# A change to a kernel

A Trainium2 kernel in raw Bass. Each change is traced through the code before it is run; then its result is given, and at the end why.

## The inputs

From the reference program:

~~~python
kernel_name = 'mk_lm_tower_d1_tok_ids512_r4_99c064'
~~~

The reference program's inputs, by name, type and shape:

~~~text
x: int32 [4, 512]
L0_tok_W: float32 [128, 50257]
L0_attn_A: float32 [128, 128]
L0_attn_B: float32 [128, 128]
L0_attn_C: float32 [128, 128]
L0_attn_Wg: float32 [128, 128]
L0_attn_bg: float32 [128]
L0_attn_Wo: float32 [128, 128]
L0_attn_bo: float32 [128]
L0_ffn_gate_w: float32 [8, 128]
L0_ffn_w1: float32 [8, 512, 128]
L0_ffn_w2: float32 [8, 128, 512]
L0_ffn_w3: float32 [8, 512, 128]
L0_ffn_sw1: float32 [512, 128]
L0_ffn_sw2: float32 [128, 512]
~~~

## The kernel

This version passes the check below. Parts that the changes do not touch are left out, as marked.

~~~python
from contextlib import ExitStack
import numpy as np
import concourse.bass as bass
from concourse import mybir
P = 128
BATCH, SEQ = 4, 512
EXPERTS, INNER = 8, 512
CHUNK = 16
CHUNKS = SEQ // CHUNK
# ... lines 10 to 37 stand in the diff
TOL = 2.0 ** -18
F32 = mybir.dt.float32
I32 = mybir.dt.int32
F16 = mybir.dt.float16
ALU = mybir.AluOpType
ACT = mybir.ActivationFunctionType
# ... lines 44 to 49 stand in the diff
    c[:, C_IDENT:C_IDENT + P] = np.eye(P)
    c[:, C_RANK:C_RANK + P] = -(j[:, None] >= j[None, :]).astype(np.float32)
    c[:, C_ONES:C_ONES + P] = 1.0
    c[:, C_REV:C_REV + P] = np.tile(EXPERTS - np.arange(EXPERTS), TILES)
    c[:, C_CARRY:C_CARRY + P] = np.tile(np.arange(TILES) > 0, EXPERTS)
# ... lines 55 to 65 stand in the diff
        def sem(name):
            return ctx.enter_context(nc.semaphore(name))
        bank = [ctx.enter_context(nc.psum_tensor(f"bank{i}", [P, 512], F32)) for i in range(8)]
# ... lines 69 to 74 stand in the diff
        bo_sb = sb("bo_sb", [P, P])
        gate_sb = sb("gate_sb", [P, EXPERTS])
        w1_hl, w3_hl = (sb(n, [P, 2, EXPERTS * INNER], F16) for n in ("w1_hl", "w3_hl"))
        w2_hl = sb("w2_hl", [P, EXPERTS * IC, 2, P], F16)
        sw1_hl, sw2_hl = (sb(n, [P, 2, INNER], F16) for n in ("sw1_hl", "sw2_hl"))
# ... lines 80 to 90 left out
        w1_sb = sb("w1_sb", [P, EXPERTS * INNER])
# ... lines 92 to 97 left out
        at, bt, ct, wgt, wot, c_nat = (sq_sb[:, i, :] for i in range(6))
# ... lines 99 to 102 left out
        rstd = sb("rstd", [P, TILES])
        norm_rows = sb("norm_rows", [P, 4, P])
# ... lines 105 to 113 stand in the diff
        wgc = sb("wgc", [P, P])
        gate_t = sb("gate_t", [P, 2, PC])
        gated = sb("gated", [P, 2, PC])
        attn_out = sb("attn_out", [P, TILES, P])
        stats2 = sb("stats2", [P, TILES, 6])
        meanvar2 = sb("meanvar2", [P, TILES, 2])
# ... lines 120 to 126 stand in the diff
        top = sb("top", [P, TILES])
        is_top = sb("is_top", [P, ET])
        rev_top = sb("rev_top", [P, ET])
        first_rev = sb("first_rev", [P, TILES])
        onehot = sb("onehot", [P, ET])
        upto = sb("upto", [P, ET])
        place = sb("place", [P, ET])
# ... lines 134 to 139 left out
        slot_f = sb("slot_f", [P, TILES])
        slot_i = sb("slot_i", [P, TILES], I32)
        past = sb("past", [1, BLOCKS * EXPERTS])
# ... lines 143 to 151 stand in the diff
        xblk_t = sb("xblk_t", [P, 2, 2 * P], F16)
        silu, prod = (w3_sb[:, i * 2 * INNER:(i + 1) * 2 * INNER].rearrange("i (u j) -> i u j", u=2) for i in range(2))
# ... lines 154 to 161 stand in the diff
        max_ready, max_turned, diag_ready, max_spread, scales_ready, ident16_ready = (
# ... lines 163 to 169 stand in the diff
        norm_turned, x_ready, pads_zero = sem("norm_turned"), sem("x_ready"), sem("pads_zero")
        pre_ready, state_ready = sem("pre_ready"), sem("state_ready")
        close_ready, close_turned, agree_ready = sem("close_ready"), sem("close_turned"), sem("agree_ready")
        seq_pre, seq_state, seq_kept = sem("seq_pre"), sem("seq_state"), sem("seq_kept")
        bg_ready, resid_ready = sem("bg_ready"), sem("resid_ready")
        wgc_done, wgc_ready, c_done, wg_done, tanh_ready, gated_ready, wo_done, attn_ready = (
            sem(n) for n in ("wgc_done", "wgc_ready", "c_done", "wg_done", "tanh_ready", "gated_ready", "wo_done",
                             "attn_ready"))
# ... lines 178 to 203 stand in the diff
                body(k, k % RING, k, BLOCKS)
            with eng.Fori(0, (hi - lo) // RING) as m:
                for v in range(RING):
                    body(m * RING + (lo + v), v, None, BLOCKS)
            for is_few, end in ((0, BLOCKS), (1, FEW)):
# ... lines 209 to 216 stand in the diff
        def part(j):
            width = EXPERTS * INNER // PARTS
            return slice(j % PARTS * width, (j % PARTS + 1) * width)
        def ts4(n):
# ... lines 221 to 245 stand in the diff
            for j in range(3 * PARTS):
                if 1 + j < PAIRS:
# ... lines 248 to 276 stand in the diff
                    for t in pair_tiles(n):
                        pool.indirect_dma_start(out=emb_rows[:, t, :], out_offset=None, in_=emb,
                                                in_offset=bass.IndirectOffsetOnAxis(ap=tok_sb[:, t:t + 1], axis=0),
# ... lines 280 to 287 left out
            pool.wait_ge(norm_ready, TILES)
            for g in range(GROUPS):
# ... lines 290 to 297 stand in the diff
                    pool.wait_ge(var2_ready, s + 1)
                    pool.tensor_tensor(rstd2[:, ts], vareps2[:, ts], cst[:, C_POW:C_POW + 2], ALU.pow
                                       ).then_inc(rstd2_ready, 1)
                if s >= 1:
                    n = s - 1
                    ts = slice(2 * n, 2 * n + 2)
# ... lines 304 to 346 stand in the diff
            pe.matmul(bank[4][:, 0:P], c_nat, wgt, start=True, stop=True).then_inc(wgc_done, 1)
            def turn_pair(n):
                if n >= 2:
                    pe.wait_ge(x_ready, n - 1)
                for i in range(2):
                    pe.wait_ge(norm_ready, 2 * n + i + 1)
                    mm = pe.transpose(bank[2 + n % 2][:, i * P:(i + 1) * P], norm_rows[:, n % 2 * 2 + i, :], ident)
                mm.then_inc(norm_turned, 1)
            turn_pair(0)
            pe.wait_ge(pads_zero, 1)
            for i in range(STEPS):
                if i < CHUNK and i % PPP == 0:
# ... lines 359 to 367 stand in the diff
                    turn_pair(i // PPP + 1)
                if i == MAX_STEP:
# ... lines 370 to 375 left out
                if i == STEPS - 3:
                    pe.wait_ge(close_ready, 1)
                    pe.transpose(bank[2][0:1, 0:P], close_row[:, 0:1], ident).then_inc(close_turned, 1)
# ... lines 379 to 381 left out
            with pe.If(ok == 0):
                pe.wait_ge(state_ready, 1 + STEPS)
# ... lines 384 to 390 stand in the diff
            pe.wait_ge(wgc_ready, 1)
            pe.wait_ge(ident16_ready, 1)
            pe.wait_ge(sh_split, 3)
            pe.wait_ge(state_ready, 1 + STEPS)
            def kept(n):
                return states[:, MAIN + n * PC:MAIN + (n + 1) * PC]
            def gate(n):
                if n >= 2:
                    pe.wait_ge(tanh_ready, n - 1)
                pe.matmul(bank[2 + n % 2][:, 0:PC], wgc[:], kept(n), start=True, stop=True).then_inc(wg_done, 1)
# ... lines 401 to 410 stand in the diff
            for s in range(PAIRS + 5):
                if s < PAIRS:
# ... lines 413 to 415 left out
                    pe.matmul(bank[n % 2][:, 0:PC], ct, kept(n), start=True, stop=True).then_inc(c_done, 1)
                if s + 1 < PAIRS:
                    gate(s + 1)
                if 0 <= s - 1 < PAIRS:
# ... lines 420 to 423 left out
                    for i in range(2):
                        mm = pe.matmul(bank[4 + n % 2][:, i * P:(i + 1) * P], gated[:, n % 2, i * P:(i + 1) * P], wot,
                                       start=True, stop=True)
                    mm.then_inc(wo_done, 1)
                if 0 <= s - 4 < PAIRS:
# ... lines 429 to 432 left out
                    for h in range(2):
                        for i in range(2):
                            mm = pe.transpose(bank[6][:].bitcast(F16)[:, (2 * h + i) * P:(2 * h + i + 1) * P],
                                              rows[:, 2 * n + i, h * P:(h + 1) * P], ident16[:])
                    mm.then_inc(rows_turned, 1)
                if 0 <= s - 5 < PAIRS:
                    n = s - 5
                    pe.wait_ge(xffn_ready, n + 1)
                    for t in range(2 * n, 2 * n + 2):
                        for h in range(2):
                            mm = pe.matmul(bank[7][:, t * 2 * EXPERTS:(t + 1) * 2 * EXPERTS],
# ... lines 444 to 451 left out
            def down(m):
                g, t = divmod(m, 4)
                if t == 0:
                    pe.wait_ge(act_low, (g + 1) * IC)
                    if g >= 2:
                        pe.wait_ge(base_ready, g - 1)
                for i in range(IC):
                    for j, (a, b) in enumerate(halves):
                        mm = pe.matmul(bank[2 + g % 2][:, t * P:(t + 1) * P],
                                       (act_hi, act_lo)[a][:, g, i, t * P:(t + 1) * P],
                                       sw2_hl[:, b, i * P:(i + 1) * P],
# ... lines 463 to 479 stand in the diff
            def turn_block(k, v, static):
                pe.wait_ge(xblk_in[v], ring_count(k, v))
                if static is None or static >= 1:
                    pe.wait_ge(xt_ready, k)
                for h in range(2):
                    mm = pe.transpose(bank[5][:].bitcast(F16)[:, h * P:(h + 1) * P], xblk[:, v, h * P:(h + 1) * P],
                                      ident16[:])
                mm.then_inc(blk_turned, 1)
# ... lines 488 to 490 left out
            def step(k, v, static, end):
                live = lambda d: static is None or 0 <= static - d < end
                u = v % 2
                if live(0):
                    e = pe.snap(expert_of[v], min_val=0, max_val=EXPERTS - 1)
                    pe.wait_ge(xt_ready, k + 1)
                    if static == 1:
                        pe.wait_ge(base_ready, GROUPS)
                    if static is None or static >= 2:
                        pe.wait_ge(prod_ready, k - 1)
                    for w_hl, hb in ((w1_hl, bank[u]), (w3_hl, bank[2 + u])):
                        w = w_hl[:].rearrange("d h c -> d (h c)")
                        for j, (a, b) in enumerate(halves):
                            mm = pe.matmul(hb[:], xblk_t[:, u, b * P:(b + 1) * P],
                                           w[:, bass.ds(e * INNER + a * EXPERTS * INNER, INNER)],
                                           start=(j == 0), stop=(j == 2))
                        mm.then_inc(h_done, 1)
                if live(-1):
                    load_expert(k + 1, (v + 1) % RING)
                    turn_block(k + 1, (v + 1) % RING, None if static is None else static + 1)
                if live(1):
                    pe.wait_ge(prod_ready, k)
                    if static is None or static >= 3:
                        pe.wait_ge(prod_low, k - 2)
                    for i in range(IC):
                        mm = pe.transpose(turned[1 - u][:, i * P:(i + 1) * P], prod[:, 1 - u, i * P:(i + 1) * P], ident)
                    mm.then_inc(prod_turned, 1)
                if live(2):
                    e2 = pe.snap(expert_of[(v - 2) % RING], min_val=0, max_val=EXPERTS - 1)
                    pe.wait_ge(prod_low, k - 1)
                    if static is None or static >= 3:
                        pe.wait_ge(outb_ready, k - 2)
                    w = w2_hl[:].rearrange("i c h d -> i (c h d)")
                    for i in range(IC):
                        at_i = e2 * (2 * INNER) + 2 * i * P
                        for a, width in ((0, 2 * P), (1, P)) if i == 0 else ((1, P), (0, 2 * P)):
                            mm = pe.matmul(bank[6][:, 0:width], (prod_hi, prod_lo)[a][:, u, i * P:(i + 1) * P],
                                           w[:, bass.ds(at_i, width)],
                                           start=(i == 0 and a == 0), stop=(i == IC - 1 and a == 0))
                    mm.then_inc(y_done, 1)
# ... lines 531 to 534 left out
        def _(act):
            for i in range(STEPS):
# ... lines 537 to 540 left out
                if 0 <= j < 2 * EXPERTS:
# ... lines 542 to 547 left out
                    else:
                        act.activation(w2_hl[:, e * IC:(e + 1) * IC, 0, :],
                                       w2_sb[:, cols].rearrange("i (c d) -> i c d", d=P), ACT.Copy, scale=scale[:, 2:3]).then_inc(w_high, 1)
# ... lines 551 to 553 left out
            with act.If(ok == 0):
                with act.Fori(0, CHUNKS) as c:
                    for p in range(CHUNK):
# ... lines 557 to 564 stand in the diff
                act.wait_ge(wg_done, n + 1)
                if n >= 2:
                    act.wait_ge(gated_ready, n - 1)
                act.activation(gate_t[:, n % 2, :], bank[2 + n % 2][:, 0:PC], ACT.Tanh, bias=half_bg[:, 0:1], scale=0.5
                               ).then_inc(tanh_ready, 1)
# ... lines 570 to 583 stand in the diff
                if s + 1 < PAIRS:
                    gate(s + 1)
                if 0 <= s - 2 < PAIRS:
                    n = s - 2
                    act.wait_ge(norm2_ready, 2 * n + 2)
                    act.activation(rows[:, 2 * n:2 * n + 2, 0:P], norm2[:, ts4(n), :], ACT.Copy).then_inc(rows_high, 1)
# ... lines 590 to 603 left out
            def step(k, v, static, end):
                live = lambda d: static is None or 0 <= static - d < end
                u = v % 2
                if live(0):
                    act.wait_ge(h_done, k * 2 + 1)
                    if static is None or static >= 2:
                        act.wait_ge(prod_ready, k - 1)
                    act.activation(silu[:, u, :], bank[u][:], ACT.Silu, scale=silu_in).then_inc(silu_ready, 1)
                if live(-1):
                    take_turned(k + 1, 1 - u)
                if live(1):
                    act.wait_ge(prod_turned, k)
                    if static is None or static >= 3:
                        act.wait_ge(y_done, k - 2)
                    act.activation(prod_hi[:, 1 - u, :], turned[1 - u][:], ACT.Copy).then_inc(prod_high, 1)
# ... lines 619 to 621 left out
        def _(dve):
            n_step = [0]
            def then_wait(ins):
                n_step[0] += 1
                ins.then_inc(dve_step, 1)
# ... lines 627 to 633 stand in the diff
            def statistics(src, st, mv, ve, tiles, ready, unit=1.0):
                for t in tiles:
                    ins = dve.bn_stats(st[:, t, :], src[:, t, :])
                then_wait(ins)
                for t in tiles:
                    ins = dve.bn_aggr(mv[:, t, :], st[:, t, :])
                then_wait(ins)
                ts = slice(tiles[0], tiles[-1] + 1)
                dve.tensor_scalar(ve[:, ts], mv[:, ts, 1], EPS, unit, ALU.add, ALU.mult).then_inc(ready, 1)
# ... lines 643 to 652 left out
            for s in range(PAIRS + 2):
                if 0 <= s - 2:
# ... lines 655 to 664 stand in the diff
                if s == 1:
# ... lines 666 to 699 left out
            def low_part(lo, hi, w, c, j):
                dve.wait_ge(w_high, (c - 1) * EXPERTS + j + 1)
                ins = dve.scalar_tensor_tensor(out=lo, in0=w, scalar=scale[:, c:c + 1], in1=hi,
# ... lines 703 to 708 left out
            def w2_low(j):
                chunks = slice(j * IC, (j + 1) * IC)
                low_part(w2_hl[:, chunks, 1, :], w2_hl[:, chunks, 0, :],
# ... lines 712 to 724 stand in the diff
            for j in range(EXPERTS - 4, EXPERTS):
                w3_low(j)
            for s in range(PAIRS + 2):
# ... lines 728 to 744 left out
                if 0 <= s - 2 < PAIRS:
                    n = s - 2
                    dve.wait_ge(rstd2_ready, n + 1)
                    if n >= 2:
                        dve.wait_ge(rows_ready, n - 1)
                    normalise(norm2, attn_out, meanvar2, rstd2, (2 * n, 2 * n + 1), n, norm2_ready)
                if 0 <= s - 1 < PAIRS:
                    n = s - 1
                    dve.wait_ge(attn_ready, n + 1)
                    statistics(attn_out, stats2, meanvar2, vareps2, (2 * n, 2 * n + 1), var2_ready, X_SCALE ** -2)
# ... lines 755 to 761 stand in the diff
            et = lambda ap: ap.rearrange("q (e t) -> q t e", e=EXPERTS)
            over = lambda ap: ap.unsqueeze(2).to_broadcast([P, TILES, EXPERTS])
# ... lines 764 to 766 left out
            then_wait(dve.tensor_reduce(te(logits[:]), both, AX.X, ALU.add))
            then_wait(dve.tensor_reduce(top[:], te(logits[:]), AX.X, ALU.max))
            then_wait(dve.tensor_tensor(te(is_top[:]), te(logits[:]), over(top[:]), ALU.is_ge))
            then_wait(dve.tensor_tensor(rev_top[:], is_top[:], rev, ALU.mult))
# ... lines 771 to 783 stand in the diff
            then_wait(dve.tensor_tensor(blocks_start[:], blocks_end[:], blocks_i[:], ALU.subtract))
            e_t = lambda ap: ap.rearrange("q (e t) -> q e t", e=EXPERTS)
            then_wait(dve.scalar_tensor_tensor(out=e_t(place_all[:]),
# ... lines 787 to 794 stand in the diff
            then_wait(dve.tensor_reduce(block_expert_f[:], k_e(past[:]), AX.X, ALU.add))
            dve.tensor_scalar(few_blocks[:], blocks_end[0:1, EXPERTS - 1:EXPERTS], float(FEW), None, ALU.is_le)
            dve.tensor_scalar(block_expert[:], block_expert_f[:], float(EXPERTS - 1), None, ALU.min
                              ).then_inc(experts_ready, 1)
            def take_down(g):
                ts = slice(4 * g, 4 * g + 4)
                dve.wait_ge(down_done, g + 1)
                dve.scalar_tensor_tensor(out=attn_out[:, ts, :],
# ... lines 803 to 809 stand in the diff
                if n == 3 * IC - 1:
# ... lines 811 to 813 left out
            def step(k, v, static, end):
                live = lambda d: static is None or 0 <= static - d < end
                u, w = v % 2, (v - 2) % RING
                if live(0):
                    dve.wait_ge(silu_ready, k + 1)
                    dve.wait_ge(h_done, k * 2 + 2)
                    if static is None or static >= 2:
                        dve.wait_ge(prod_turned, k - 1)
                    dve.scalar_tensor_tensor(out=prod[:, u, :], in0=bank[2 + u][:], scalar=prod_scale, in1=silu[:, u, :],
# ... lines 823 to 831 stand in the diff
                                      ).then_inc(prod_low, 1)
                if live(2) and live(0):
                    out_first()
                if live(1):
                    low_half()
                if live(2):
# ... lines 838 to 857 stand in the diff
        "bg": row(np.asarray(L0_attn_bg).reshape(P, 1)),
# ... lines 859 to 865 left out
    }
# ... lines 867 to 875 stand in the diff
~~~

## The check

Each version is built for the chip and then run in the instruction-level simulator with its race detector on. The run must end, and the outputs must be finite and agree with the reference within bounds. A version can fail by a data race, a semaphore race, a deadlock, NaN or inf, wrong values, a read of memory that it has not written, or a refusal by the build. The simulator fills memory that was never written with NaN and refuses most reads of bytes that still belong to an earlier tile. The race detector takes semaphore waits and drains, with what follows from them, as order. Queue order serves between TensorE's matmuls and transposes, except in the row-tile case below; on another engine it does not order a compute instruction's write after an earlier compute instruction's read, whatever the distance. It also counts as data races, when nothing orders them, two engines on one PSUM bank and 32-partition quadrant, reads included; two matmuls from different row tiles of one tiling mode into one bank and quadrant; and two Pool instructions in which different Q7 cores both read or both write the same 16 partitions, the cores being counted from each operand's start partition. A wait on an engine's compute instruction covers its earlier compute instructions. Most reads of SBUF or PSUM bytes last written under another tensor's name are refused, padding included.

## Change 1, to the kernel above

~~~diff
--- before.py
+++ after.py
@@ -10,28 +10,28 @@
 WARM = 40
 MEET = 5
 COLS = CHUNKS * BATCH
-PADC = -(-WARM // CHUNK) * BATCH
-XW = COLS + PADC
+PADK = -(-WARM // CHUNK)
+XB = PADK + CHUNKS
+XW = BATCH * XB
 STEPS = WARM + CHUNK
 MAIN = (1 + WARM) * COLS
-TILES = BATCH * SEQ // P
+ROWS = BATCH * SEQ
+TILES = ROWS // P
 GROUPS = TILES // 4
 GC = 4 * P
-PPT = P // COLS
-PPP = 2 * PPT
+PPP = 2
 PAIRS = TILES // 2
 PC = 2 * P
 MAX_STEP = 32
 HIGH_STEP = MAX_STEP + 6
-FIRST_TILE = -WARM % CHUNK // PPT
+FIRST_TILE = -WARM % CHUNK
 IC = INNER // P
 PARTS = 8
-GELUS = 8
+UPS = 4
 WEIGHTS = 6
 BLOCKS = TILES + EXPERTS - 1
-ROW = 2 * P + 4
-NO_ROW = 4096
 RING = 4
+INVERT_AT = 3
 FEW = BLOCKS // RING * RING
 X_SCALE = 2.0 ** 8
 EPS = 1e-5
@@ -44,6 +44,7 @@
 AX = mybir.AxisListType
 C_IDENT, C_RANK, C_ONES, C_REV, C_CARRY, C_BLOCK, C_POW = 0, 128, 256, 384, 512, 640, 824
 C_END = 840
+C_LANE, C_NTH, C_ROW, C_SPARE, C_LATE = 0, 128, 151, 167, 190
 def shape_constants():
     c = np.zeros((P, C_END), np.float32)
     j = np.arange(P)
@@ -55,11 +56,15 @@
     c[:, C_BLOCK:C_BLOCK + BLOCKS * EXPERTS] = np.repeat(np.arange(BLOCKS), EXPERTS)
     c[:, C_POW:C_POW + TILES] = -0.5
     return c
-def row_ids():
-    q, t = np.arange(P)[:, None], np.arange(TILES)[None, :]
-    pos = (q // BATCH % CHUNKS) * CHUNK + PPT * t + q // COLS
-    return np.stack([(q % BATCH) * SEQ + pos, t * P + q], -1).astype(np.int32)
-def build(nc, tok, ids, consts, emb, sq, bg, bo, gate, w1, w3, w2, sw1, sw2, out, dispatch, resid):
+def index_constants():
+    c = np.zeros((P, C_LATE), np.float32)
+    q, t, k = np.arange(P)[:, None], np.arange(TILES)[None, :], np.arange(BLOCKS)[None, :]
+    c[:, C_LANE:C_LANE + P] = np.arange(P)
+    c[:, C_NTH:C_NTH + BLOCKS] = k
+    c[:, C_ROW:C_ROW + TILES] = q * TILES + t + 1
+    c[:, C_SPARE:C_SPARE + BLOCKS] = ROWS + k * P + q + 1
+    return c
+def build(nc, tok, consts, places, emb, sq, bg, bo, gate, w1, w3, w2, sw1, sw2, out, x_rows):
     with ExitStack() as ctx:
         def sb(name, shape, dt=F32):
             return ctx.enter_context(nc.sbuf_tensor(name, shape, dt))
@@ -69,6 +74,7 @@
         turned = (bank[4], bank[7])
         tok_sb = sb("tok_sb", [P, TILES], I32)
         cst = sb("cst", [P, C_END])
+        late = sb("late", [P, C_LATE])
         sq_sb = sb("sq_sb", [P, 6, P])
         bg_sb = sb("bg_sb", [P, 1])
         half_bg = sb("half_bg", [P, 1])
@@ -105,9 +111,9 @@
         x_in = sb("x_in", [P, CHUNK * XW])
         states = sb("states", [P, (1 + STEPS) * COLS])
         piece = sb("piece", [P, CHUNK, BATCH])
-        diff = sb("diff", [P, COLS - BATCH])
-        diff2 = sb("diff2", [P, COLS - BATCH])
-        close = sb("close", [P, COLS - BATCH])
+        diff = sb("diff", [P, BATCH, CHUNKS - 1])
+        diff2 = sb("diff2", [P, BATCH, CHUNKS - 1])
+        close = sb("close", [P, BATCH, CHUNKS - 1])
         close_row = sb("close_row", [P, 1])
         agree = sb("agree", [1, 1])
         agree_i = sb("agree_i", [1, 1], I32)
@@ -120,7 +126,7 @@
         vareps2 = sb("vareps2", [P, TILES])
         rstd2 = sb("rstd2", [P, TILES])
         norm2 = sb("norm2", [P, 4, P])
-        rows = sb("rows", [P, TILES, ROW], F16)
+        rows = sb("rows", [P, TILES, 2 * P], F16)
         x_ffn = sb("x_ffn", [P, 2, TILES * P], F16)
         ET = EXPERTS * TILES
         logits = sb("logits", [P, ET])
@@ -143,9 +149,13 @@
         block_expert_f = sb("block_expert_f", [1, BLOCKS])
         block_expert = sb("block_expert", [1, BLOCKS], I32)
         few_blocks = sb("few_blocks", [1, 1], I32)
-        fill = sb("fill", [P, ROW], F16)
-        ids_all = sb("ids_all", [P, BLOCKS, 4], F16)
-        gelu = w1_sb[:].rearrange("i (n j) -> i n j", n=GELUS)
+        lane_i, nth_i = (sb(n, [P, TILES], I32) for n in ("lane_i", "nth_i"))
+        nth_hot = sb("nth_hot", [P, TILES, BLOCKS], F16)
+        nth_row = sb("nth_row", [P, TILES, BLOCKS], F16)
+        spare = sb("spare", [P, BLOCKS])
+        row_of = sb("row_of", [P, BLOCKS], I32)
+        ups = (bank[0], bank[1], bank[5], bank[6])
+        lane_hot = w1_sb[:, 2 * INNER:2 * INNER + TILES * P // 2].bitcast(F16).rearrange("q (t p) -> q t p", p=P)
         act_hi, act_lo = (w[:, 0:TILES * P * IC // 2].bitcast(F16).rearrange("i (g n j) -> i g n j", g=GROUPS, n=IC)
                           for w in (states, w3_sb))
         xblk = sb("xblk", [P, RING, 2 * P], F16)
@@ -154,8 +164,6 @@
         out_part = sb("out_part", [P, 2, P])
         prod_hi, prod_lo = (w1_sb[:, i * INNER:(i + 1) * INNER].bitcast(F16).rearrange("i (u j) -> i u j", u=2)
                             for i in range(2))
-        idb = [sb(f"idb{i}", [P, 2], I32) for i in range(RING)]
-        res_blk = [sb(f"res_blk{i}", [P, P]) for i in range(RING)]
         out_blk = [sb(f"out_blk{i}", [P, P]) for i in range(RING)]
         tok_in, small_in = sem("tok_in"), sem("small_in")
         w_in = [sem(f"w_in{j}") for j in range(3 * PARTS)]
@@ -163,7 +171,7 @@
             sem(n) for n in ("max_ready", "max_turned", "diag_ready", "max_spread", "scales_ready", "ident16_ready"))
         w_high, sh_split, w_split = sem("w_high"), sem("sh_split"), sem("w_split")
         sh_weights_in = sem("sh_weights_in")
-        ids_in, filled, fill_stored = sem("ids_in"), sem("filled"), sem("fill_stored")
+        late_in, blank = sem("late_in"), sem("blank")
         gathered = [sem(f"gathered{n}") for n in range(PAIRS)]
         dve_step = sem("dve_step")
         var_ready, rstd_ready, norm_ready = sem("var_ready"), sem("rstd_ready"), sem("norm_ready")
@@ -178,26 +186,24 @@
         var2_ready, rstd2_ready, rows_ready, rows_turned, xffn_ready, logits_done = (
             sem(n) for n in ("var2_ready", "rstd2_ready", "rows_ready", "rows_turned", "xffn_ready", "logits_done"))
         norm2_ready, rows_high = sem("norm2_ready"), sem("rows_high")
-        onehot_ready, counts_done, slots_ready, experts_ready = (
-            sem(n) for n in ("onehot_ready", "counts_done", "slots_ready", "experts_ready"))
-        dispatched = sem("dispatched")
+        onehot_ready, counts_done, hots_ready, inverse_done, index_ready, experts_ready = (
+            sem(n) for n in ("onehot_ready", "counts_done", "hots_ready", "inverse_done", "index_ready",
+                             "experts_ready"))
+        x_stored = sem("x_stored")
         up_done, gelu_done, act_high, down_done, base_ready, base_stored = (
             sem(n) for n in ("up_done", "gelu_done", "act_high", "down_done", "base_ready", "base_stored"))
         act_low = sem("act_low")
-        all_ids_in = sem("all_ids_in")
         xblk_in = [sem(f"xblk_in{i}") for i in range(RING)]
-        res_in = [sem(f"res_in{i}") for i in range(RING)]
         out_stored = [sem(f"out_stored{i}") for i in range(RING)]
-        id_copied, blk_turned, xt_ready, h_done, silu_ready, prod_ready = (
-            sem(n) for n in ("id_copied", "blk_turned", "xt_ready", "h_done", "silu_ready", "prod_ready"))
+        blk_turned, xt_ready, h_done, silu_ready, prod_ready = (
+            sem(n) for n in ("blk_turned", "xt_ready", "h_done", "silu_ready", "prod_ready"))
         prod_turned, prod_high, prod_low, y_done, part_ready, outb_ready = (
             sem(n) for n in ("prod_turned", "prod_high", "prod_low", "y_done", "part_ready", "outb_ready"))
-        res_zero, first_id_copied = sem("res_zero"), sem("first_id_copied")
         block = ctx.enter_context(nc.Block())
-        def pipelined(eng, body, lag, at_end=None):
+        def pipelined(eng, body, lag):
             eng.wait_ge(experts_ready, 1)
             few = eng.value_load(few_blocks[0:1, 0:1], min_val=0, max_val=1)
-            lo = RING
+            lo = 2 * RING
             hi = lo + (BLOCKS - lo) // RING * RING
             assert hi == FEW
             for k in range(lo):
@@ -209,8 +215,6 @@
                 with eng.If(few == is_few):
                     for k in range(hi, end + lag):
                         body(k, k % RING, k, end)
-                    if at_end:
-                        at_end(end)
         def pair_tiles(n):
             t = (FIRST_TILE + 2 * n) % TILES
             return (t, t + 1)
@@ -221,25 +225,20 @@
             return slice(n % 2 * 2, n % 2 * 2 + 2)
         def ring_count(k, v):
             return (k - v) * (16 // RING) + 16
+        x_at = x_in[:].rearrange("h (p b k) -> h p b k", p=CHUNK, b=BATCH)
+        by_batch = lambda ap: ap.rearrange("h (b c) -> h b c", b=BATCH)
         scale, unscale = scale_i[:].bitcast(F32), unscale_i[:].bitcast(F32)
         silu_in, prod_scale, y_unscale, gelu_in, act_scale, base_unscale = (factor[:, i:i + 1] for i in range(6))
         @block.sync
         def _(sp):
-            def store_base(g):
-                sp.wait_ge(base_ready, g + 1)
-                sp.dma_start(resid.rearrange("(t p) d -> p t d", p=P)[:, 4 * g:4 * g + 4, :],
-                             attn_out[:, 4 * g:4 * g + 4, :]).then_inc(base_stored, 16)
-            def load_block(k, v, static):
-                if static is None or static >= RING:
-                    sp.wait_ge(blk_turned, k - (RING - 1))
-                sp.dma_start(xblk[:, v, :], dispatch[bass.ds(k * P, P), 0:2 * P]).then_inc(xblk_in[v], 16)
+            def per_tile(rows_of, g):
+                return rows_of.rearrange("(q t) d -> q t d", t=TILES)[:, 4 * g:4 * g + 4, :]
             sp.dma_start(tok_sb[:], tok).then_inc(tok_in, 16)
             sp.dma_start(cst[:], consts).then_inc(small_in, 16)
             sp.dma_start(sq_sb[:], sq).then_inc(small_in, 16)
             sp.dma_start(bg_sb[:], bg).then_inc(small_in, 16)
             sp.dma_start(bo_sb[:], bo.to_broadcast([P, P])).then_inc(small_in, 16)
             sp.dma_start(gate_sb[:], gate).then_inc(small_in, 16)
-            sp.dma_start(rows[:].bitcast(I32)[:, :, P:P + 2], ids).then_inc(ids_in, 16)
             sp.wait_ge(gathered[0], 32)
             sp.dma_start(sw1_sb[:], sw1).then_inc(sh_weights_in, 16)
             sp.dma_start(sw2_sb[:], sw2).then_inc(sh_weights_in, 16)
@@ -248,29 +247,17 @@
                     sp.wait_ge(gathered[1 + j], 32)
                 w_sb, w = ((w1_sb, w1), (w3_sb, w3), (w2_sb, w2))[j // PARTS]
                 sp.dma_start(w_sb[:, part(j)], w[:, part(j)]).then_inc(w_in[j], 16)
-            sp.wait_ge(filled, 2)
-            sp.dma_start(dispatch.rearrange("(k p) c -> p k c", p=P),
-                         fill[:].unsqueeze(1).to_broadcast([P, BLOCKS, ROW])).then_inc(fill_stored, 16)
-            for g in range(GROUPS - 1):
-                store_base(g)
-            sp.wait_ge(dispatched, 16 * TILES)
-            load_block(0, 0, 0)
-            sp.dma_start(ids_all[:], dispatch.rearrange("(k p) c -> p k c", p=P)[:, :, 2 * P:ROW]).then_inc(all_ids_in, 16)
-            load_block(1, 1, 1)
-            store_base(GROUPS - 1)
-            for k in range(2, RING):
-                load_block(k, k, k)
-            with sp.Fori(0, BLOCKS // RING - 1) as m:
-                for v in range(RING):
-                    load_block(m * RING + (RING + v), v, None)
-            for k in range(BLOCKS // RING * RING, BLOCKS):
-                load_block(k, k % RING, k)
-            for v in range(RING):
-                sp.wait_ge(xblk_in[v], 16 * len(range(v, BLOCKS, RING)))
+            sp.dma_start(late[:], places).then_inc(late_in, 16)
+            for g in range(GROUPS):
+                sp.wait_ge(rows_ready, 2 * g + 2)
+                sp.dma_start(per_tile(x_rows, g), rows[:, 4 * g:4 * g + 4, :]).then_inc(x_stored, 16)
+            for g in range(GROUPS):
+                sp.wait_ge(base_ready, g + 1)
+                sp.dma_start(per_tile(out[0:ROWS, :], g), attn_out[:, 4 * g:4 * g + 4, :]).then_inc(base_stored, 16)
+            sp.wait_ge(base_stored, 16 * GROUPS)
         @block.gpsimd
         def _(pool):
-            pool.memset(fill[:, 0:2 * P], 0.0).then_inc(filled, 1)
-            pool.memset(fill[:].bitcast(I32)[:, P:P + 2], NO_ROW).then_inc(filled, 1)
+            pool.memset(xblk[:], 0.0).then_inc(blank, 1)
             pool.wait_ge(tok_in, 16)
             for n in range(PAIRS + 2):
                 if n < PAIRS:
@@ -290,8 +277,6 @@
                 ts = slice(4 * g, 4 * g + 4)
                 pool.tensor_tensor(emb_rows[:, ts, :], emb_rows[:, ts, :],
                                    bo_sb[:].unsqueeze(1).to_broadcast([P, 4, P]), ALU.add).then_inc(resid_ready, 1)
-            for i in range(RING):
-                pool.memset(res_blk[i][:], 0.0).then_inc(res_zero, 1)
             for s in range(PAIRS + 1):
                 if s < PAIRS:
                     ts = slice(2 * s, 2 * s + 2)
@@ -304,43 +289,38 @@
                     pool.wait_ge(rows_high, n + 1)
                     pool.tensor_tensor(rows[:, ts, P:2 * P], norm2[:, ts4(n), :], rows[:, ts, 0:P], ALU.subtract
                                        ).then_inc(rows_ready, 1)
-            pool.wait_ge(fill_stored, 16)
-            pool.wait_ge(ids_in, 16)
-            pool.wait_ge(rows_ready, PAIRS)
-            pool.wait_ge(slots_ready, 1)
-            for t in range(TILES):
-                pool.indirect_dma_start(out=dispatch, out_offset=bass.IndirectOffsetOnAxis(ap=slot_i[:, t:t + 1], axis=0),
-                                        in_=rows[:, t, :], in_offset=None).then_inc(dispatched, 16)
-            pool.wait_ge(all_ids_in, 16)
-            pool.wait_ge(res_zero, RING)
-            last_row = pool.to_reg(TILES * P - 1)
-            def step(k, v, static, end):
-                if static is None:
-                    pool.wait_ge(id_copied, k - 1)
-                if static is None or static < end:
-                    if static is None or static >= RING:
-                        pool.wait_ge(out_stored[v], ring_count(k - RING, v))
-                    pool.tensor_copy(idb[v][:], ids_all[:].bitcast(I32).rearrange("p k c -> p (k c)")[:, bass.ds(k * 2, 2)]
-                                     ).then_inc(first_id_copied if static == 0 else id_copied, 1)
-                    pool.wait_ge(base_stored, 16 * GROUPS)
-                    if static == 0:
-                        pool.wait_ge(first_id_copied, 1)
-                    else:
-                        pool.wait_ge(id_copied, k)
-                    pool.indirect_dma_start(out=res_blk[v][:], out_offset=None, in_=resid,
-                                            in_offset=bass.IndirectOffsetOnAxis(ap=idb[v][:, 1:2], axis=0),
-                                            bounds_check=last_row, oob_is_err=False).then_inc(res_in[v], 16)
-                if static is None or 2 <= static:
-                    w = (v - 2) % RING
-                    pool.wait_ge(all_ids_in, 16)
-                    pool.wait_ge(outb_ready, k - 1)
-                    pool.indirect_dma_start(out=out, out_offset=bass.IndirectOffsetOnAxis(ap=idb[w][:, 0:1], axis=0),
-                                            in_=out_blk[w][:], in_offset=None,
-                                            bounds_check=last_row, oob_is_err=False).then_inc(out_stored[w], 16)
-            def all_stored(end):
+            pool.wait_ge(blank, 1)
+            pool.wait_ge(x_stored, 16 * GROUPS)
+            pool.wait_ge(index_ready, 1)
+            last_row = pool.to_reg(ROWS - 1)
+            def take_block(k):
+                if k >= RING:
+                    pool.wait_ge(blk_turned, k - RING + 1)
+                pool.indirect_dma_start(out=xblk[:, k % RING, :], out_offset=None, in_=x_rows,
+                                        in_offset=bass.IndirectOffsetOnAxis(ap=row_of[:, k:k + 1], axis=0),
+                                        bounds_check=last_row, oob_is_err=False).then_inc(xblk_in[k % RING], 16)
+            def add_block(k):
+                pool.wait_ge(outb_ready, k + 1)
+                pool.indirect_dma_start(out=out, out_offset=bass.IndirectOffsetOnAxis(ap=row_of[:, k:k + 1], axis=0),
+                                        in_=out_blk[k % RING][:], in_offset=None, compute_op=ALU.add
+                                        ).then_inc(out_stored[k % RING], 16)
+            for k in range(RING):
+                take_block(k)
+            pool.wait_ge(experts_ready, 1)
+            few = pool.value_load(few_blocks[0:1, 0:1], min_val=0, max_val=1)
+            pool.wait_ge(base_stored, 16 * GROUPS)
+            for k in range(FEW):
+                if k + RING < BLOCKS:
+                    take_block(k + RING)
+                add_block(k)
+            with pool.If(few == 0):
+                for k in range(FEW, BLOCKS):
+                    add_block(k)
                 for v in range(RING):
-                    pool.wait_ge(out_stored[v], 16 * len(range(v, end, RING)))
-            pipelined(pool, step, 2, all_stored)
+                    pool.wait_ge(out_stored[v], 16 * len(range(v, BLOCKS, RING)))
+            for v in range(RING):
+                pool.wait_ge(out_stored[v], 16 * len(range(v, FEW, RING)))
+                pool.wait_ge(xblk_in[v], 16 * len(range(v, BLOCKS, RING)))
         @block.tensor
         def _(pe):
             pe.wait_ge(small_in, 80)
@@ -359,9 +339,8 @@
                     pe.wait_ge(x_ready, i // PPP + 1)
                 shift = -((i - WARM) // CHUNK)
                 p = (i - WARM) % CHUNK
-                x_at = p * XW + PADC - shift * BATCH
                 pre = bank[i % 2][:, 0:COLS]
-                pe.matmul(pre, bt, x_in[:, x_at:x_at + COLS], start=True, stop=False)
+                pe.matmul(by_batch(pre), bt, x_at[:, p, :, PADK - shift:XB - shift], start=True, stop=False)
                 pe.wait_ge(state_ready, i + 1)
                 pe.matmul(pre, at, states[:, i * COLS:(i + 1) * COLS], start=False, stop=True).then_inc(pre_ready, 1)
                 if i % PPP == 0 and i // PPP + 1 < PAIRS:
@@ -384,7 +363,7 @@
                 with pe.Fori(0, CHUNKS) as c:
                     for p in range(CHUNK):
                         pre = bank[p % 2][:, 0:BATCH]
-                        pe.matmul(pre, bt, x_in[:, bass.ds(c * BATCH + (p * XW + PADC), BATCH)], start=True, stop=False)
+                        pe.matmul(pre.unsqueeze(2), bt, x_at[:, p, :, bass.ds(c + PADK, 1)], start=True, stop=False)
                         pe.wait_ge(seq_state, c * CHUNK + (p + 1))
                         pe.matmul(pre, at, piece[:, (p - 1) % CHUNK, :], start=False, stop=True).then_inc(seq_pre, 1)
                 pe.wait_ge(seq_kept, CHUNKS)
@@ -401,10 +380,10 @@
             halves = ((0, 0), (0, 1), (1, 0))
             def up(n):
                 g, i = divmod(n, IC)
-                if n >= 2:
-                    pe.wait_ge(gelu_done, n - 1)
+                if n >= UPS:
+                    pe.wait_ge(act_low, n - UPS + 1)
                 for j, (a, b) in enumerate(halves):
-                    mm = pe.matmul(bank[n % 2][:], sw1_hl[:, a, i * P:(i + 1) * P], x_ffn[:, b, g * GC:(g + 1) * GC],
+                    mm = pe.matmul(ups[n % UPS][:], sw1_hl[:, a, i * P:(i + 1) * P], x_ffn[:, b, g * GC:(g + 1) * GC],
                                    start=(j == 0), stop=(j == 2))
                 mm.then_inc(up_done, 1)
             gate(0)
@@ -463,17 +442,24 @@
                                        start=(i == 0 and j == 0), stop=(i == IC - 1 and j == 2))
                 if t == 3:
                     mm.then_inc(down_done, 1)
+            pe.wait_ge(attn_ready, PAIRS)
             up(2)
             up(3)
             pe.wait_ge(onehot_ready, 1)
             pe.matmul(bank[4][:, 0:P], ones, onehot[:], start=True, stop=True)
-            pe.matmul(bank[5][:, 0:P], cst[:, C_RANK:C_RANK + P], onehot[:], start=True, stop=True).then_inc(counts_done, 1)
-            for n in range(4, 2 * IC):
+            pe.matmul(bank[4][:, P:2 * P], cst[:, C_RANK:C_RANK + P], onehot[:], start=True, stop=True).then_inc(counts_done, 1)
+            for n in range(UPS, IC + UPS):
                 up(n)
             for m in range(TILES):
-                if m + 2 * IC < GROUPS * IC:
-                    up(m + 2 * IC)
+                if m + IC + UPS < GROUPS * IC:
+                    up(m + IC + UPS)
                 down(m)
+                if m == INVERT_AT:
+                    pe.wait_ge(hots_ready, 1)
+                    for t in range(TILES):
+                        mm = pe.matmul(bank[4][:, 0:BLOCKS], lane_hot[:, t, :], nth_row[:, t, :],
+                                       start=(t == 0), stop=(t == TILES - 1))
+                    mm.then_inc(inverse_done, 1)
             pe.wait_ge(w_split, 3)
             pe.wait_ge(experts_ready, 1)
             pe.wait_ge(base_ready, GROUPS - 1)
@@ -557,8 +543,8 @@
                         act.wait_ge(seq_pre, c * CHUNK + (p + 1))
                         act.activation(piece[:, p, :], bank[p % 2][:, 0:BATCH], ACT.Tanh).then_inc(seq_state, 1)
                     act.wait_ge(seq_state, c * CHUNK + (CHUNK + 1))
-                    act.activation(states[:, MAIN:].rearrange("h (p k) -> h p k", k=COLS)[:, :, bass.ds(c * BATCH, BATCH)],
-                                   piece[:], ACT.Copy).then_inc(seq_kept, 1)
+                    act.activation(states[:, MAIN:].rearrange("h (p b c) -> h p b c", p=CHUNK, b=BATCH)[:, :, :, bass.ds(c, 1)],
+                                   piece[:].unsqueeze(3), ACT.Copy).then_inc(seq_kept, 1)
                     act.wait_ge(seq_kept, c + 1)
             act.wait_ge(bg_ready, 1)
             def gate(n):
@@ -570,14 +556,12 @@
             def shared(n):
                 if n < GROUPS * IC:
                     act.wait_ge(up_done, n + 1)
-                    if n >= GELUS:
-                        act.wait_ge(act_low, n - GELUS + 1)
-                    act.activation(gelu[:, n % GELUS, :], bank[n % 2][:], ACT.Gelu, scale=gelu_in).then_inc(gelu_done, 1)
+                    act.activation(ups[n % UPS][:], ups[n % UPS][:], ACT.Gelu, scale=gelu_in).then_inc(gelu_done, 1)
                 if n >= 1:
                     m = n - 1
                     g, i = divmod(m, IC)
                     act.wait_ge(gelu_done, m + 1)
-                    act.activation(act_hi[:, g, i, :], gelu[:, m % GELUS, :], ACT.Copy, scale=act_scale
+                    act.activation(act_hi[:, g, i, :], ups[m % UPS][:], ACT.Copy, scale=act_scale
                                    ).then_inc(act_high, 1)
             gate(0)
             for s in range(PAIRS + 4):
@@ -627,7 +611,7 @@
                 dve.wait_ge(dve_step, n_step[0])
             dve.memset(states[:, 0:COLS], 0.0).then_inc(state_ready, 1)
             dve.memset(piece[:, CHUNK - 1, :], 0.0).then_inc(seq_state, 1)
-            dve.memset(x_in[:].rearrange("h (p k) -> h p k", k=XW)[:, :, 0:PADC], 0.0).then_inc(pads_zero, 1)
+            dve.memset(x_at[:, :, :, 0:PADK], 0.0).then_inc(pads_zero, 1)
             dve.wait_ge(small_in, 80)
             dve.tensor_scalar(half_bg[:], bg_sb[:], 0.5, None, ALU.mult).then_inc(bg_ready, 1)
             dve.tensor_copy(ident16[:], ident).then_inc(ident16_ready, 1)
@@ -655,10 +639,11 @@
                     n = s - 2
                     dve.wait_ge(rstd_ready, n + 1)
                     normalise(norm_rows, emb_rows, meanvar, rstd, pair_tiles(n), n, norm_ready)
-                    p0 = PPT * pair_tiles(n)[0]
+                    p0 = pair_tiles(n)[0]
                     dve.wait_ge(norm_turned, n + 1)
-                    dve.tensor_copy(x_in[:, p0 * XW:(p0 + PPP) * XW].rearrange("h (p k) -> h p k", k=XW)[:, :, PADC:XW],
-                                    bank[2 + n % 2][:, 0:PC].rearrange("h (p k) -> h p k", k=COLS)).then_inc(x_ready, 1)
+                    dve.tensor_copy(x_at[:, p0:p0 + PPP, :, PADK:XB],
+                                    bank[2 + n % 2][:, 0:PC].rearrange("h (p b c) -> h p b c", p=PPP, b=BATCH)
+                                    ).then_inc(x_ready, 1)
                 if s < PAIRS:
                     dve.wait_ge(gathered[s], 32)
                     statistics(emb_rows, stats, meanvar, vareps, pair_tiles(s), var_ready)
@@ -712,13 +697,12 @@
                          w2_sb[:, j * INNER:(j + 1) * INNER].rearrange("i (c d) -> i c d", d=P), 2, j)
             for j in range(EXPERTS - 4):
                 w3_low(j)
-            met, last = (1 + WARM - MEET) * COLS, (1 + STEPS - MEET) * COLS
+            met, last = (by_batch(states[:, i * COLS:(i + 1) * COLS]) for i in (WARM - MEET, STEPS - MEET))
             dve.wait_ge(state_ready, 1 + STEPS - MEET)
-            then_wait(dve.tensor_tensor(diff[:], states[:, met - COLS + BATCH:met],
-                                        states[:, last - COLS:last - BATCH], ALU.subtract))
+            then_wait(dve.tensor_tensor(diff[:], met[:, :, 1:CHUNKS], last[:, :, 0:CHUNKS - 1], ALU.subtract))
             then_wait(dve.tensor_tensor(diff2[:], diff[:], diff[:], ALU.mult))
             then_wait(dve.tensor_scalar(close[:], diff2[:], TOL * TOL, None, ALU.is_le))
-            dve.tensor_reduce(close_row[:], close[:], AX.X, ALU.min).then_inc(close_ready, 1)
+            dve.tensor_reduce(close_row[:], close[:].rearrange("h b c -> h (b c)"), AX.X, ALU.min).then_inc(close_ready, 1)
             dve.wait_ge(close_turned, 1)
             then_wait(dve.tensor_reduce(agree[:], bank[2][0:1, 0:P], AX.X, ALU.min))
             dve.tensor_copy(agree_i[:], agree[:]).then_inc(agree_ready, 1)
@@ -755,7 +739,7 @@
             def act_low_half(n):
                 g, i = divmod(n, IC)
                 dve.wait_ge(act_high, n + 1)
-                dve.scalar_tensor_tensor(out=act_lo[:, g, i, :], in0=gelu[:, n % GELUS, :], scalar=act_scale,
+                dve.scalar_tensor_tensor(out=act_lo[:, g, i, :], in0=ups[n % UPS][:], scalar=act_scale,
                                          in1=act_hi[:, g, i, :], op0=ALU.mult, op1=ALU.subtract
                                          ).then_inc(act_low, 1)
             te = lambda ap: ap.rearrange("q (t e) -> q t e", e=EXPERTS)
@@ -771,13 +755,14 @@
             then_wait(dve.tensor_reduce(first_rev[:], te(rev_top[:]), AX.X, ALU.max))
             dve.tensor_tensor(et(onehot[:]), te(rev), over(first_rev[:]), ALU.is_equal).then_inc(onehot_ready, 1)
             act_low_half(0)
+            act_low_half(1)
             dve.wait_ge(counts_done, 1)
             dve.wait_ge(onehot_ready, 1)
             then_wait(dve.tensor_tensor_scan(upto[:], cst[:, C_CARRY:C_CARRY + ET], bank[4][:, 0:ET], 0.0,
                                              ALU.mult, ALU.add))
             counts = upto[:].rearrange("q (e t) -> q e t", e=EXPERTS)[:, :, TILES - 1]
             dve.tensor_scalar(blocks_i0[:], counts, float(P - 1), None, ALU.add)
-            then_wait(dve.tensor_tensor(place[:], bank[5][:, 0:ET], upto[:], ALU.add))
+            then_wait(dve.tensor_tensor(place[:], bank[4][:, P:P + ET], upto[:], ALU.add))
             then_wait(dve.tensor_scalar(blocks_i[:], blocks_i0[:], 7, None, ALU.logical_shift_right))
             then_wait(dve.tensor_tensor_scan(blocks_end[:], cst[:, C_ONES:C_ONES + EXPERTS], blocks_i[:], 0.0,
                                              ALU.mult, ALU.add))
@@ -787,8 +772,27 @@
                                                in0=blocks_start[:].unsqueeze(2).to_broadcast([P, EXPERTS, TILES]),
                                                scalar=float(P), in1=e_t(place[:]), op0=ALU.mult, op1=ALU.add))
             then_wait(dve.tensor_tensor(place_own[:], place_all[:], onehot[:], ALU.mult))
+            act_low_half(2)
             then_wait(dve.tensor_reduce(slot_f[:], et(place_own[:]), AX.X, ALU.add))
-            dve.tensor_copy(slot_i[:], slot_f[:]).then_inc(slots_ready, 1)
+            then_wait(dve.tensor_copy(slot_i[:], slot_f[:]))
+            dve.tensor_scalar(lane_i[:], slot_i[:], P - 1, None, ALU.bitwise_and)
+            then_wait(dve.tensor_scalar(nth_i[:], slot_i[:], 7, None, ALU.logical_shift_right))
+            lanes = late[:, C_LANE:C_LANE + P].unsqueeze(1).to_broadcast([P, TILES, P])
+            nths = late[:, C_NTH:C_NTH + BLOCKS].unsqueeze(1).to_broadcast([P, TILES, BLOCKS])
+            row_no = late[:, C_ROW:C_ROW + TILES].unsqueeze(2).to_broadcast([P, TILES, BLOCKS])
+            dve.wait_ge(late_in, 16)
+            then_wait(dve.tensor_tensor(nth_hot[:], nths, nth_i[:].unsqueeze(2).to_broadcast([P, TILES, BLOCKS]),
+                                        ALU.is_equal))
+            dve.tensor_tensor(nth_row[:], nth_hot[:], row_no, ALU.mult)
+            dve.tensor_tensor(lane_hot[:], lanes, lane_i[:].unsqueeze(2).to_broadcast([P, TILES, P]),
+                              ALU.is_equal).then_inc(hots_ready, 1)
+            act_low_half(3)
+            act_low_half(4)
+            dve.wait_ge(inverse_done, 1)
+            then_wait(dve.scalar_tensor_tensor(out=spare[:], in0=bank[4][:, 0:BLOCKS], scalar=0.0,
+                                               in1=late[:, C_SPARE:C_SPARE + BLOCKS], op0=ALU.is_equal, op1=ALU.mult))
+            dve.scalar_tensor_tensor(out=row_of[:], in0=bank[4][:, 0:BLOCKS], scalar=-1.0, in1=spare[:],
+                                     op0=ALU.add, op1=ALU.add).then_inc(index_ready, 1)
             k_e = lambda ap: ap.rearrange("q (k e) -> q k e", e=EXPERTS)
             then_wait(dve.tensor_tensor(k_e(past[:]), k_e(cst[0:1, C_BLOCK:C_BLOCK + BLOCKS * EXPERTS]),
                                         blocks_end[0:1, :].unsqueeze(1).to_broadcast([1, BLOCKS, EXPERTS]), ALU.is_ge))
@@ -803,7 +807,7 @@
                                          in0=bank[2 + g % 2][:].rearrange("q (t d) -> q t d", t=4),
                                          scalar=base_unscale, in1=attn_out[:, ts, :], op0=ALU.mult, op1=ALU.add
                                          ).then_inc(base_ready, 1)
-            for n in range(1, GROUPS * IC):
+            for n in range(5, GROUPS * IC):
                 act_low_half(n)
                 if n - 5 in range(EXPERTS):
                     w2_low(n - 5)
@@ -823,9 +827,8 @@
                                              op0=ALU.mult, op1=ALU.mult).then_inc(prod_ready, 1)
                 def out_first():
                     dve.wait_ge(y_done, k - 1)
-                    dve.wait_ge(res_in[w], ring_count(k - 2, w))
-                    dve.scalar_tensor_tensor(out=out_part[:, u, :], in0=bank[6][:, P:2 * P], scalar=y_unscale,
-                                             in1=res_blk[w][:], op0=ALU.mult, op1=ALU.add).then_inc(part_ready, 1)
+                    dve.tensor_scalar(out_part[:, u, :], bank[6][:, P:2 * P], y_unscale, None, ALU.mult
+                                      ).then_inc(part_ready, 1)
                 def low_half():
                     dve.wait_ge(prod_high, k)
                     dve.tensor_tensor(prod_lo[:, 1 - u, :], turned[1 - u][:], prod_hi[:, 1 - u, :], ALU.subtract
@@ -838,20 +841,21 @@
                     if not live(0):
                         out_first()
                     dve.wait_ge(part_ready, k - 1)
+                    if static is None or static - 2 >= RING:
+                        dve.wait_ge(out_stored[w], ring_count(k - 2 - RING, w))
                     dve.scalar_tensor_tensor(out=out_blk[w][:], in0=bank[6][:, 0:P], scalar=y_unscale,
                                              in1=out_part[:, u, :], op0=ALU.mult, op1=ALU.add).then_inc(outb_ready, 1)
             pipelined(dve, step, 2)
-_ARGS = ("tok", "ids", "consts", "emb", "sq", "bg", "bo", "gate", "w1", "w3", "w2", "sw1", "sw2")
+_ARGS = ("tok", "consts", "places", "emb", "sq", "bg", "bo", "gate", "w1", "w3", "w2", "sw1", "sw2")
 def kernel(x, L0_tok_W, L0_attn_A, L0_attn_B, L0_attn_C, L0_attn_Wg, L0_attn_bg, L0_attn_Wo, L0_attn_bo,
            L0_ffn_gate_w, L0_ffn_w1, L0_ffn_w2, L0_ffn_w3, L0_ffn_sw1, L0_ffn_sw2):
     import concourse.bacc as bacc
     from concourse.bass_utils import run_bass_kernel_spmd
     row = np.ascontiguousarray
-    tok = np.asarray(x).reshape(BATCH, CHUNKS, TILES, PPT).transpose(3, 1, 0, 2).reshape(P, TILES)
     arrays = {
-        "tok": row(tok),
-        "ids": row_ids(),
+        "tok": row(np.asarray(x).reshape(P, TILES)),
         "consts": shape_constants(),
+        "places": index_constants(),
         "emb": row(np.asarray(L0_tok_W).T),
         "sq": row(np.stack([np.asarray(w).T for w in (L0_attn_A, L0_attn_B, L0_attn_C, L0_attn_Wg, L0_attn_Wo)]
                            + [np.asarray(L0_attn_C)], 1)),
@@ -867,9 +871,8 @@
     nc = bacc.Bacc("TRN2", target_bir_lowering=False, num_devices=1)
     aps = [nc.dram_tensor(n, arrays[n].shape, mybir.dt.from_np(arrays[n].dtype), kind="ExternalInput").ap()
            for n in _ARGS]
-    out = nc.dram_tensor("out", (BATCH * SEQ, P), F32, kind="ExternalOutput").ap()
-    dispatch = nc.dram_tensor("dispatch", (BLOCKS * P, ROW), F16).ap()
-    resid = nc.dram_tensor("resid", (TILES * P, P), F32).ap()
-    build(nc, *aps, out, dispatch, resid)
+    out = nc.dram_tensor("out", (ROWS + BLOCKS * P, P), F32, kind="ExternalOutput").ap()
+    x_rows = nc.dram_tensor("x_rows", (ROWS, 2 * P), F16).ap()
+    build(nc, *aps, out, x_rows)
     got = run_bass_kernel_spmd(nc, [arrays], core_ids=[0])
-    return got.results[0]["out"].reshape(BATCH, SEQ, P)
+    return got.results[0]["out"][0:ROWS].reshape(BATCH, SEQ, P)
~~~

### Trace

1. The diff in order.
- Constants: PADK=-(-40//16)=3, CHUNKS=32, XB=35, XW=140, COLS=128, ROWS=2048, TILES=16, GROUPS=4, IC=4, UPS=4, INVERT_AT=3, BLOCKS=23, RING=4, FEW=20.
- `index_constants` feeds `late` [128,190]; `row_ids` goes.
- SBUF: `diff`, `diff2`, `close` become 3-D; `rows` loses four columns. New are `lane_i`, `nth_i`, `nth_hot`, `nth_row`, `spare`, `row_of`. `lane_hot` lies on `w1_sb`. `gelu`, `idb`, `res_blk`, `fill`, `ids_all` go.
- `ups` = banks 0, 1, 5, 6, replacing SBUF `gelu`.
- Semaphores: `late_in`, `blank`, `hots_ready`, `inverse_done`, `index_ready`, `x_stored` come; the dispatch ones go.
- SP: stores `x_rows` and the base rows of `out`.
- Pool: gathers blocks from `x_rows`, accumulates blocks into `out`.
- PE: `x_at` operands, the `up` ring of four, counts in bank 4, the inversion matmuls at m == 3.
- ACT: Gelu in place in PSUM; `seq_kept` copy by batch.
- DVE: pads, `x_at` copy, meeting test, index code, `act_low_half` calls moved between index instructions, `out_first`, `out_stored` wait.
- Host: layout, `out` enlarged by BLOCKS*P rows.

2. Recurrence layout. The old `met - COLS + BATCH` starts in block WARM-MEET = 35; the new `met` is block 35, and `last` is block STEPS-MEET = 51. `dve.wait_ge(state_ready, 1 + STEPS - MEET)` is 52, covering blocks 0 to 51. For column b*32+c, chunk c+1 at step 35 is matched with chunk c at step 51, 16 steps later, which is the same token position. `PADK - shift:XB - shift` at i=0: shift = -((-40)//16) = 3, giving 0:32; at i=40: shift 0, giving 3:35. Both hold 32 columns inside 35. Pads 0:3 are zeroed by DVE under `pads_zero`, which PE waits for. FIRST_TILE = -40 % 16 = 8, and i=0 reads p=8, the first pair; consistent.

3. Inverse index values. Row numbers run to 127*16+15+1 = 2048, exactly representable in F16. `nth_row` is written just before `lane_hot`, whose increment is `hots_ready`; a wait on a later compute instruction of one engine covers the earlier compute one. `lane_hot` occupies `w1_sb` words 1024 to 2048, and `prod_hi`/`prod_lo` occupy 0 to 1024, so these do not overlap. The w1 low parts are issued in lines left out, so their place is not settled here.

4. Bank sharing at the start of the shared expert. Could up(2) into bank 5 meet DVE still reading the wo result? `pe.wait_ge(attn_ready, PAIRS)` precedes it. up(3) uses bank 6, last holding row transposes; PE has passed `pe.wait_ge(xffn_ready, n + 1)` up to n=7, provided `xffn_ready` counts that bank's readers, whose lines are left out. Counts now go to bank 4 columns 0:128 and 128:256, again behind `attn_ready`.

5. In-place Gelu. ACT writes bank `ups[n % UPS]` in F32, a legal 4-byte PSUM write. The Copy waits `gelu_done` m+1, and DVE's low half waits `act_high` n+1. The next up on that bank waits `act_low` n-UPS+1, after the DVE read. So ACT, DVE and PE are ordered on each bank. That protection makes `up` depend on how far DVE's halves have gone, which needs counting.

6. Who increments `act_low`? Only `act_low_half`. In DVE order: half(0), half(1), wait `counts_done`, index work, half(2), more index work, `hots_ready`, half(3), half(4), `dve.wait_ge(inverse_done, 1)`. The remaining halves are in `for n in range(5, GROUPS * IC)`, after the index instructions. Thus `act_low` is at most 5 until `inverse_done` comes.

7. PE order. up(2) and up(3) wait for nothing in `act_low`. Then PE waits `onehot_ready` and issues the counts, so DVE can go on past `counts_done`. `range(UPS, IC + UPS)` is 4 to 7:
- up(4) needs `act_low` >= 1 and up(5) needs 2: halves 0 and 1.
- up(6) needs 3: half(2), after `counts_done`, already issued.
- up(7) needs 4: half(3), which needs `act_high` 4, hence up(3), already issued.
No cycle yet.

8. The tile loop. Its guard is `m + IC + UPS < GROUPS * IC`, or m+8 < 16, so m = 0 to 7 issue up(8) to up(15).
- m=0: up(8) waits `act_low` >= 5. half(4) needs `act_high` 5, hence up(4); met. down(0) waits `act_low` >= 4; met.
- m=1: up(9) waits `act_low` >= 9-4+1 = 6. The sixth increment is half(5).
half(5) lies behind `dve.wait_ge(inverse_done, 1)`.

9. Who gives `inverse_done`? Only `mm.then_inc(inverse_done, 1)`, under `if m == INVERT_AT` with INVERT_AT = 3, after the up and down calls of that m. PE would have to pass up(9), up(10) and up(11), needing `act_low` 6, 7 and 8, to get there. Could the wait be met otherwise, by a half issued early in an omitted line? The printed loop begins at 5 and the printed calls are 0 to 4, each half once, so the sixth is unavailable. Could PE overtake its wait? A wait stands in PE's stream, and the page on TensorE allows only weight loads to be pulled ahead, while matmuls stay in program order. PE waits for DVE at `act_low` 6, and DVE waits for PE at `inverse_done` 1.

10. Consequences for the other engines. ACT stops at `up_done` 10; Pool stops at `index_ready`; SP stops in its base stores, since `base_ready` needs `take_down` in the DVE loop. None adds to `act_low` or `inverse_done`.

11. Remaining places. Pool's gather into `xblk` waits `blank`, and later rounds wait `blk_turned`; gathers wait `x_stored` 64. The accumulating DMAs read `out` after `base_stored` 64. Spare slots use rows from 2048 on, k*128+q, distinct and inside the enlarged `out`. Those spare rows are never initialised before an accumulating read, which would be a question of its own, but it is met only after `index_ready`, which never comes.

12. Weighing. The cycle up(9) → half(5) → `inverse_done` → m == 3 → up(9) is fixed by program order and counts, independent of timing or data. The accumulate on fresh rows lies beyond it. Nothing earlier in the printed lines shows a race or an illegal operand. The forecast is a deadlock in the shared expert's tile loop at m = 1.

Verdict before the run: it deadlocks (chance of passing: 3 in 100).

### Result

The version deadlocked.

~~~text
DeadlockException: Deadlock detected!
simulate(): machine quiescent with 64 timeline(s) still parked — deadlock:
  core 0 I-1008: parked on SemWait { wait: SyncWait { sync_type: semaphore, id: 192, ant_name: Some("act_low"), wait_mode: sem_ge_imm, wait_value: Some(6), wait_reg: None }, receive_overhead_ns: 29 }
  core 0 I-1026: parked on DeviceAc
~~~

## Trying a fix

Steps 8 and 9 found it: the message's wait for `act_low` 6 is that of `up(9)` at m = 1, while `half(5)` stands behind `inverse_done`, given only at `INVERT_AT = 3`. With the halves where change 1 puts them, the inversion must come before `up(9)`; m = 0 is the one place in the tile loop that allows this. The second line is cut.

~~~diff
--- before.py
+++ after.py
@@ -32,5 +32,5 @@
 BLOCKS = TILES + EXPERTS - 1
 RING = 4
-INVERT_AT = 3
+INVERT_AT = 0
 FEW = BLOCKS // RING * RING
 X_SCALE = 2.0 ** 8
~~~

At m = 0 `up(8)` needs five halves and `down(0)` four, all before the `inverse_done` wait. `hots_ready` follows DVE's reads of the counts, so bank 4 is free for the inversion. Then `half(5)` needs `act_high` 6, hence `up(6)`, already issued, and later halves keep the same distance. The risk is what the deadlock hid: the accumulating DMAs read spare rows of `out` never written, and the gather and block loops run for the first time. Chance of passing: 77 in 100.

The patched version passed the check.

The run confirms that with `INVERT_AT = 0` the wait cycle is gone and that nothing behind it fails the check; the patched version was not run on a chip. The patch cures the fault. It gives up the order with `INVERT_AT = 3`, in which up(9) to up(11) and down(1) to down(3) were placed before PE's wait for `hots_ready`; with the halves where change 1 puts them, that order could never run. Issuing halves 5 to 7 ahead of the `inverse_done` wait would be another place to mend, untested.

## Why change 1 failed

The deciding rule is in the code: of two increments, neither can come first when each is issued behind a wait for the other. Before the change, DVE's index code waited for nothing from PE's tile loop, so the halves always followed. The Trainium skill's page on debugging hangs lists an unsatisfiable set of semaphore waits as a cause of kernel hangs, so a chip would hang too; not run.

The trace in hindsight. Steps 8 and 9 decided it: the cycle they name is the one that the run met.

Step 7 is false in "half(3), which needs `act_high` 4, hence up(3)". In `shared(n)` the Copy of m = n - 1 follows `act.wait_ge(up_done, n + 1)`, so `act_high` 4 needs `up_done` 5, hence up(4). Step 8 is false likewise in "`act_high` 5, hence up(4)"; it needs up(5). Neither adds a cycle, since up(4) and up(5) need only `act_low` 1 and 2.

Steps 3 and 4 leave points to omitted lines. Step 11's doubt over accumulating into unwritten rows of `out` remains in the patched version, where the check did not object; on a chip it is not run.

To carry over. When a buffer ring's free signal comes from an engine that also waits for a result of the refilling engine, count the frees issued before that wait against the refills placed before the result.
